# A change to a kernel

A Trainium2 kernel in raw Bass for eight cores. Each change is traced through the code before it is run; then its result is given, and at the end why.

## The inputs

From the reference program:

~~~python
kernel_name = 'mk_seq_preln_d1_jaxref_1024_35d2e1'
def setup_inputs(seed: int = 0):
    np.random.seed(seed)
    _w = jnp.asarray
    def _L0_attn_setup():
        import jax, jax.numpy as jnp
        import numpy as np
        EMBED = 1024
        N_HEAD = 16
        HEAD_DIM = EMBED // N_HEAD
        key = jax.random.key(seed)
        ks = jax.random.split(key, 9)
        def xavier(k, shape, fan_in, fan_out):
            bound = float(np.sqrt(6.0 / (fan_in + fan_out)))
            return jax.random.uniform(k, shape, jnp.float32, -bound, bound)
        x = jax.random.normal(ks[0], (4, 2048, EMBED), jnp.float32)
        wq = xavier(ks[1], (N_HEAD, EMBED, HEAD_DIM), EMBED, HEAD_DIM)
        wk = xavier(ks[2], (N_HEAD, EMBED, HEAD_DIM), EMBED, HEAD_DIM)
        wv = xavier(ks[3], (N_HEAD, EMBED, HEAD_DIM), EMBED, HEAD_DIM)
        bq = jnp.zeros((N_HEAD, 1, HEAD_DIM), jnp.float32)
        bk = jnp.zeros((N_HEAD, 1, HEAD_DIM), jnp.float32)
        bv = jnp.zeros((N_HEAD, 1, HEAD_DIM), jnp.float32)
        bnd = 1.0 / float(np.sqrt(EMBED))
        wo = jax.random.uniform(ks[4], (EMBED, EMBED), jnp.float32, -bnd, bnd)
        bo = jax.random.uniform(ks[5], (EMBED,), jnp.float32, -bnd, bnd)
        return {'x': x, 'wq': wq, 'bq': bq, 'wk': wk, 'bk': bk, 'wv': wv, 'bv': bv, 'wo': wo, 'bo': bo}
    _L0_attn_in = _L0_attn_setup()
    def _L0_ffn_setup():
        import jax, jax.numpy as jnp
        import numpy as np
        D_IN, D_HID = (1024, 4096)
        def _ternary(key, shape):
            return jax.random.randint(key, shape, -1, 2).astype(jnp.float32)
        def _tlin(x, w, s):
            return jnp.einsum('bsi,oi->bso', x, w) * s
        key = jax.random.key(seed)
        ks = jax.random.split(key, 12)
        inv = lambda fan: 1.0 / np.sqrt(fan).astype(np.float32)
        return {'x': jax.random.normal(ks[0], (4, 2048, D_IN), dtype=jnp.float32), 'w1_w': _ternary(ks[1], (D_HID, D_IN)), 'w1_s': jax.random.uniform(ks[2], (D_HID,), dtype=jnp.float32) * inv(D_IN), 'w2_w': _ternary(ks[3], (D_HID, D_IN)), 'w2_s': jax.random.uniform(ks[4], (D_HID,), dtype=jnp.float32) * inv(D_IN), 'h1_w': _ternary(ks[5], (D_HID, D_HID)), 'h1_s': jax.random.uniform(ks[6], (D_HID,), dtype=jnp.float32) * inv(D_HID), 'h2_w': _ternary(ks[7], (D_HID, D_HID)), 'h2_s': jax.random.uniform(ks[8], (D_HID,), dtype=jnp.float32) * inv(D_HID), 'w3_w': _ternary(ks[9], (D_IN, D_HID)), 'w3_s': jax.random.uniform(ks[10], (D_IN,), dtype=jnp.float32) * inv(D_HID)}
    _L0_ffn_in = _L0_ffn_setup()
    _d = {
        "L0_attn_x": _L0_attn_in["x"],
        "L0_attn_wq": _L0_attn_in["wq"],
        "L0_attn_bq": _L0_attn_in["bq"],
        "L0_attn_wk": _L0_attn_in["wk"],
        "L0_attn_bk": _L0_attn_in["bk"],
        "L0_attn_wv": _L0_attn_in["wv"],
        "L0_attn_bv": _L0_attn_in["bv"],
        "L0_attn_wo": _L0_attn_in["wo"],
        "L0_attn_bo": _L0_attn_in["bo"],
        "L0_ffn_w1_w": _L0_ffn_in["w1_w"],
        "L0_ffn_w1_s": _L0_ffn_in["w1_s"],
        "L0_ffn_w2_w": _L0_ffn_in["w2_w"],
        "L0_ffn_w2_s": _L0_ffn_in["w2_s"],
        "L0_ffn_h1_w": _L0_ffn_in["h1_w"],
        "L0_ffn_h1_s": _L0_ffn_in["h1_s"],
        "L0_ffn_h2_w": _L0_ffn_in["h2_w"],
        "L0_ffn_h2_s": _L0_ffn_in["h2_s"],
        "L0_ffn_w3_w": _L0_ffn_in["w3_w"],
        "L0_ffn_w3_s": _L0_ffn_in["w3_s"],
    }
    _x0 = _d["L0_attn_x"]
    _d["L0_attn_x"] = jax.random.normal(jax.random.fold_in(jax.random.key(seed), 1), (8, 2048, 1024), dtype=_x0.dtype)
    del _x0
    return _d
~~~

## The kernel

This version passes the check below. Parts that the changes do not touch are left out, as marked.

~~~python
import itertools
import numpy as np
from contextlib import ExitStack
import concourse.bass as bass
import concourse.mybir as mybir
from concourse.bass_utils import run_bass_kernel_spmd
F32 = mybir.dt.float32
BF16 = mybir.dt.bfloat16
AF = mybir.ActivationFunctionType
ALU = mybir.AluOpType
AX = mybir.AxisListType
B, S, D, H, E, HID = 8, 2048, 1024, 16, 64, 4096
KD = D // 128
KH = HID // 128
NPAIR = H // 2
TC = S // 128
QS = float(8.0 ** -0.5)
LN_EPS = 1e-5
THALF = S // 2
ARENA_SIZE = 211968
NBOTH = 5
UNITS = ([(j, h) for j in range(NBOTH) for h in range(2)] + [(j, 0) for j in range(NBOTH, 8)]
         + [(j, 1) for j in range(NBOTH, 8)])
# ... lines 24 to 26 left out
NPB = 8
KSTEP = 60
OSTART = 32 * (8 + NBOTH) + 12
OASTART = 380
VLAG = 4
VRUN = 4
TURN = 0.3
def side_items():
    out = []
    def window(a, b, *part):
        out.extend((x, a, b) for x in part)
    for j in range(1, 8):
        both = j <= NBOTH
        window(KSTEP * (j - 1), KSTEP * j - 4,
               *([("q", j - 1, 1)] if both else []), ("k", j, 0),
               *([("nq", j - 1, 1)] if both else []), ("k", j, 1), ("nk", j, 0), ("q", j, 0),
               ("nk", j, 1), *([("v", 2 * j - 2), ("v", 2 * j - 1)] if j <= 4 else []), ("nq", j, 0))
    window(7 * KSTEP, OSTART - 10, ("q", NBOTH, 1))
    for j in range(NBOTH, 7):
# ... lines 46 to 55 stand in the diff
    jobs, users, left, came = {}, {}, {}, {}
    def job(name, eng, us, after, prio, lag):
        jobs[name] = (eng, us, prio, lag)
        left[name] = len(after)
        came[name] = 0.0
        for a in after:
            users.setdefault(a, []).append(name)
    for c in range(TC):
        g = [i for i, (a, b) in enumerate(GROUPS) if a <= c < b][0]
        job(("x", c), "in", 0.0, [], 0, 0.0)
        job(("bn", c), "DVE", 1.6, [("x", c)], (2, c), 0.0)
        job(("nz", c), "ACT", 1.19, [("nw", g)] + ([("tr", c - 4)] if c >= 4 else []), (1, c), 0.1)
        job(("tr", c), "PE", 0.55, [("nz", c)] + ([("kt", c - 2)] if c >= 2 else []), (0, c), 0.2)
        job(("kt", c), "ACT", 0.97, [("tr", c)], (1, c), 0.1)
        job(("v", c), "PE", 1.74, [("kt", c), ("wv", 0)] + ([("kv", c - 2)] if c >= 2 else []), (3, c), 0.2)
# ... lines 71 to 76 left out
    for x, (w, blk) in enumerate((("k", 0), ("q", 0), ("k", 1), ("q", 1), ("k", 2), ("k", 3))):
        after = [("kt", 4 * blk + 3)] + ([("kq", x - 1 if x == 5 else x - 2)] if x >= 2 else [])
        job(("qk", x), "PE", 1.74, after, (0, 50 + x), 0.2)
# ... lines 80 to 91 left out
    while ("fm", 2) not in begun:
# ... lines 93 to 103 left out
        for e in ready:
            can = [n for n in ready[e] if n[1] == nextc.get(n[0], 0)]
            if can and busy[e] <= now + 1e-9:
# ... lines 107 to 112 left out
                for u in users.get(n, []):
# ... lines 114 to 122 left out
def pe_pick(ready, rank, val, now):
    best = None
    for n in ready:
        if n[0] == "S":
# ... lines 127 to 138 left out
def timetable(side, norms, late_values):
# ... lines 140 to 142 left out
    def job(name, eng, us, after, prio, lag=None):
        after = [a for a in after if a is not None]
        eng_of[name], took[name], left[name], rank[name] = eng, us, len(after), prio
        late[name] = {"PE": 0.27, "ACT": 0.08, "DVE": 0.1, "SP": 2.3}[eng] if lag is None else lag
        users.setdefault(name, [])
        for a in after:
# ... lines 149 to 152 left out
    for it in range(NS):
        I, c = divmod(it, TC)
        j, qb = BLOCKS[I]
        h = qb // 2
        after = [("E", it - 2) if it >= 2 else None]
        if it % 32 == 0 and (j or h):
            after += [("F", at[("q", j, h)])] + ([("F", at[("k", j, 1)])] if j and not h else [])
        job(("S", it), "PE", 0.216, after, (0, 0))
        after = [("S", it)] + ([("V", it - NPB, 0), ("V", it - NPB, 1)] if it >= NPB else [])
        if it % 32 == 0:
            after += [("M", x) for x in (norms.index(("nq", j, h)), norms.index(("nk", j, 1))) if x >= 3]
        job(("E", it), "ACT", 1.1, after, (1, it))
        after = [("E", it)] + ([("C", I - 1)] if c == 0 and I else [])
        if I == 0 and c in late_values:
            after += [("vk", c)]
        if c == 0 and j == 4 and h == 0:
            after += [("F", at[("v", 7)])]
        for o in range(2):
            job(("V", it, o), "PE", 0.216, after, (1, it + VLAG))
        if c == TC - 1 and I < NB - 1:
            job(("C", I), "DVE", 1.4, [("V", it, 0), ("V", it, 1), ("D", I - 2) if I >= 2 else None], (0, 0))
            job(("DR", I), "SP", 1.1, [("C", I), ("RC", I - 1) if I else None], (0, it), 4.5)
            job(("RC", I), "DVE", 0.25, [("DR", I)], (1, 0))
            job(("DB", I), "SP", 4.5, [("RC", I), ("D", I - 1) if I else None], (0, it), 6.5)
            job(("D", I), "DVE", 1.4, [("DB", I)], (2, 0))
    total, done = {}, {}
    for x, a, b in side:
        total[a] = total.get(a, 0) + 2 * rounds_of(x) + 6
    for x, (item, a, b) in enumerate(side):
        kind, nr = item[0], rounds_of(item)
        free = ("F", x - 1) if x else None
        want = done.get(a, 0)
        done[a] = want + 2 * nr + 6
        if kind == "l":
            job(("R", x, 0), "PE", 1.0, [free, ("ST", KD - 1)], (1, a))
            job(("F", x), "DVE", 2.2, [("R", x, 0)], (1, 0))
            job(("VA", item[1]), "DVE", 1.0, [("F", x)], (1, 0))
            continue
        for r in range(2 * nr):
            after = ([free] if x else [("vk", c) for c in late_values]) if r == 0 else [("R", x, r - 1)] if r == nr else []
            if kind in ("nk", "nq") and r == 0:
# ... lines 194 to 199 stand in the diff
        last = [("R", x, 2 * nr - 1)]
        if kind in ("q", "k"):
            n = norms.index(("n" + kind,) + item[1:])
            job(("F", x), "DVE", 1.3, last, (1, 0))
# ... lines 204 to 210 stand in the diff
            job(("F", x), "DVE", 1.3, last, (1, 0))
            job(("M", n), "DVE", 0.5, [("F", x)], (1, 0))
        else:
            m = item[1]
            job(("F", x), "DVE", 1.5, last + ([("ST", m - 1)] if m else []), (1, 0))
            job(("ST", m), "DVE", 4.2 if m else 2.8, [("F", x)], (3, 0))
            for y in (2 * m, 2 * m + 1):
                job(("X", y), "SP", 0.6, [("F", x)], (1, y), 4.0)
    for y in range(16):
        job(("A", y), "DVE", 1.4, [("RS", 0)], (4, y))
    job(("RT", 0), "ACT", 2.4, [("VA", 0), ("VA", 1)], (0, 0), 0.2)
    job(("RS", 0), "DVE", 4.8, [("RT", 0)], (1, 0))
    engines = ("PE", "ACT", "DVE", "SP")
    ready = {e: [] for e in engines}
# ... lines 225 to 232 left out
    while n_left:
        for t, n in [y for y in soon if y[0] <= now + 1e-9]:
            soon.remove((t, n))
            if n in gate:
                held.add(n)
# ... lines 238 to 240 left out
        for e in engines:
            while ready[e] and busy[e] <= now + 1e-9:
# ... lines 243 to 249 left out
                if pick[0] == "S":
# ... lines 251 to 281 left out
def build_nc():
    nc = bass.Bass("TRN2", target_bir_lowering=False)
    xst = nc.dram_tensor("xst", [128, KD * S], F32, kind="ExternalInput").ap()
    xtm_d = nc.dram_tensor("xtm", [TC, 128, D], F32, kind="ExternalInput").ap()
# ... lines 286 to 291 left out
    bv_d = nc.dram_tensor("bvr", [128, D], F32, kind="ExternalInput").ap()
    bo_d = nc.dram_tensor("bo", [128, 8], F32, kind="ExternalInput").ap()
    w1_d = nc.dram_tensor("w1", [KH, 128, KD * 128], F32, kind="ExternalInput").ap()
    w2_d = nc.dram_tensor("w2", [KH, 128, KD * 128], F32, kind="ExternalInput").ap()
    h1_d = nc.dram_tensor("h1", [KH, 128, KH * 128], F32, kind="ExternalInput").ap()
    h2_d = nc.dram_tensor("h2", [KH, 128, KH * 128], F32, kind="ExternalInput").ap()
    w3_d = nc.dram_tensor("w3", [KD, 128, KH * 128], F32, kind="ExternalInput").ap()
# ... lines 299 to 302 left out
    s3_d = nc.dram_tensor("s3", [128, KD], F32, kind="ExternalInput").ap()
    out_fm = nc.dram_tensor("out_fm", [128, KD * S], F32, kind="ExternalOutput").ap()
    x2hbm = nc.dram_tensor("x2hbm", [128, KD * S], F32, kind="Internal").ap()
    xn1d = nc.dram_tensor("xn1d", [128, KD * THALF], BF16, kind="Internal").ap()
# ... lines 307 to 311 left out
    bo_sb = nc.alloc_sbuf_tensor("bo_sb", [128, 8], F32)[:]
# ... lines 313 to 316 left out
    s3_sb = nc.alloc_sbuf_tensor("s3_sb", [128, KD], F32)[:]
# ... lines 318 to 321 left out
    q_sb = at("q_sb", 0, NPAIR * S, BF16)
    k_sb = at("k_sb", 32768, NPAIR * S, BF16)
    v_sb = at("v_sb", 65536, TC * NPAIR * 192, BF16)
    wv_sb = at("wv_sb", 114688, 8192, BF16)
    wo_sb = at("wo_sb", 114688, 8192, BF16)
# ... lines 327 to 380 left out
    with es:
        s_v = es.enter_context(nc.semaphore("s_v"))
# ... lines 383 to 390 left out
        idx_of = {it_: x for x, it_ in enumerate(items)}
        norms = [("nq", 0, 0), ("nk", 0, 0), ("nk", 0, 1)] + [x for x in items if x[0] in ("nq", "nk")]
        norm_no = {x: i for i, x in enumerate(norms)}
        pf_before = [sum(1 for y in items[:x] if y[0] != "o") for x in range(len(items) + 1)]
# ... lines 395 to 397 left out
        for p in itertools.chain(*steps["PE"]):
            if p[0] == "V":
                seen[p[1]] = seen.get(p[1], 0) + 1
# ... lines 401 to 426 left out
        def wkey(w, j, h):
            return ("q4", j) if w == "q" and h == 1 and NBOTH <= j <= 6 else (w, j)
# ... lines 429 to 436 left out
        def x2p(b, m):
            if b < 2:
                return x2a[b][:, m * 512:(m + 1) * 512]
            return x2b[2 * (b - 2) + m // 4][:, (m % 4) * 512:(m % 4 + 1) * 512]
        sem = {}
        for nm in ("x0", "x1", "x2", "x3", "x4", "x5", "x6", "x7", "bqk", "bv", "cst", "id", "on",
# ... lines 443 to 445 left out
                   "scx", "exp", "rnd", "ev", "pd", "ab", "pf", "da", "rc", "db", "dc", "ml",
                   "xr0", "xr1", "xr2", "xr3", "x2e", "st0", "st1", "va", "lnx", "rl", "xn0",
# ... lines 448 to 451 left out
        NP3 = KD // 2
# ... lines 453 to 488 left out
        def landed(p, name):
# ... lines 490 to 507 left out
        with nc.psum_tensor("ps_f", [128, 4096], F32) as ps_f:
# ... lines 509 to 514 left out
            def pbank(b):
                return ps_f[:, b * 512:(b + 1) * 512]
            with nc.Block() as blk:
                def xres_slot(x):
                    if x < 16:
                        return x2p(x % 2, x // 2), "xa", 16
                    if x < 24:
                        return xearly[:, (x - 16) * 512:(x - 15) * 512], "xe%d" % (x - 16), 1
                    if x < 28:
                        return xres[:, (x - 24) * 512:(x - 23) * 512], "xr%d" % (x - 24), 1
                    return xlast[:, (x - 28) * 512:(x - 27) * 512], "xl%d" % (x - 28), 1
                def xres_load(g, x):
                    b, m = (x % 2, x // 2) if x < 16 else (2 + (x - 16) // 8, x % 8)
                    dst, landed, _ = xres_slot(x)
                    g.dma_start(dst, xst[:, m * S + b * 512: m * S + (b + 1) * 512]
                                ).then_inc(sem[landed], 16)
                @blk.gpsimd
                def _(g):
# ... lines 533 to 553 left out
                    loads = []
                    for w, j, b in wloads[4:]:
# ... lines 556 to 559 left out
                        loads.append((done_at[u - 1] if u else -1, w, j, u, y))
                        content[b] = (w, j)
                    v_done = done_at[idx_of[("v", 7)]]
                    first_wo = min(I for I in sent_at if sent_at[I] >= v_done)
                    for p in range(8):
                        loads.append((sent_at[first_wo + p], "o", p, 0, first_wo + p))
                    for x in range(16):
                        y = 4 * 4 + x // 3
                        loads.append((sent_at[y], "x", x, 0, y))
                    loads.sort(key=lambda y: y[0])
                    for at_, w, j, u, y in loads:
                        if w == "o" and j == 0:
                            g.wait_ge(sem["pd"], idx_of[("v", 7)] + 1)
                            g.wait_ge(sem["vp"], TC)
                        elif u:
                            g.wait_ge(sem["pd"], u)
                        elif w == "x":
                            if j == 0:
                                g.wait_ge(sem["rnd"], 2 * TC * 16)
                        elif w != "o":
                            g.wait_ge(sem["qp"], 6)
                        if y is not None:
                            g.wait_ge(sem["dc"], 32 * (y + 1))
                        if w == "o":
                            g.dma_start(wo_sb[:, j * 1024:(j + 1) * 1024], wo_d[:, j * 1024:(j + 1) * 1024]
                                        ).then_inc(sem["wo"], 16)
                        elif w == "x":
                            xres_load(g, j)
                        else:
                            load_w(w, j)
# ... lines 590 to 596 stand in the diff
                    def load_x(c):
                        if c >= 8:
                            sy.wait_ge(sem["xt"], c - 7)
                        sy.dma_start(xin(c), xtm_d[c]).then_inc(sem["x%d" % (c % 8)], 16)
                    for c in range(3):
                        load_x(c)
                    for c in range(3, TC):
                        d = c - (3 if c < 6 else 4)
                        sy.wait_ge(sem["x%d" % (d % 8)], 16 * (d // 8 + 1))
                        load_x(c)
                        if c == 5:
                            sy.dma_start(bqs, bq_d).then_inc(sem["bqk"], 16)
                            sy.dma_start(bks, bk_d).then_inc(sem["bqk"], 16)
                        elif c == 9:
                            sy.dma_start(bvrep_sb, bv_d).then_inc(sem["bv"], 16)
                    for dst, src in ((ones_f, ones_c), (bo_sb, bo_d), (s1_sb, s1_d), (s2_sb, s2_d),
# ... lines 613 to 620 left out
                    def den_rep(I):
# ... lines 622 to 625 left out
                        if I >= 1:
                            sy.wait_ge(sem["ml"], 2 * I)
                        sy.dma_start(rb[0:64, :], dend[2 * I:2 * I + 1].partition_broadcast(64)
                                     ).then_inc(sem["dc"], 16)
                        sy.dma_start(rb[64:128, :], dend[2 * I + 1:2 * I + 2].partition_broadcast(64)
                                     ).then_inc(sem["dc"], 16)
                    def store_x2(m, b):
                        sy.wait_ge(sem["x2e"], 2 * m + b + 1)
                        sy.dma_start(x2hbm[:, m * S + b * 512: m * S + (b + 1) * 512],
                                     x2p(b, m)).then_inc(sem["st0"], 16)
# ... lines 636 to 645 left out
                    for x in range(16):
                        b, m = 2 + x // 8, x % 8
                        sy.wait_ge(sem["x2e"], 16 + x + 1)
                        sy.dma_start(x2hbm[:, m * S + b * 512: m * S + (b + 1) * 512],
                                     x2p(b, m)).then_inc(sem["st1"], 16)
                @blk.tensor
                def _(t):
                    def transposes(c):
# ... lines 654 to 659 left out
                        for k in range(KD):
# ... lines 661 to 665 left out
                    def first_qk(x):
# ... lines 667 to 673 left out
                        for k in range(KD):
                            ins = t.matmul(pbank(qk0_bank[x]),
# ... lines 676 to 678 left out
                                           start=(k == 0), stop=(k == KD - 1))
                        ins.then_inc(sem["qp"], 1)
                    def v_chunk(c):
# ... lines 682 to 686 left out
                        for k in range(KD):
                            ins = t.matmul(pbank(6 + c % 2),
# ... lines 689 to 691 left out
                                           start=(k == 0), stop=(k == KD - 1))
                        ins.then_inc(sem["vp"], 1)
                    def first_norm(x):
# ... lines 695 to 701 left out
                        for b in range(2):
                            ins = t.matmul(pbank(4 + b), ones_bf,
# ... lines 704 to 715 left out
                    def scores(it):
# ... lines 717 to 721 left out
                        elif it % 32 == 0:
                            need = [("q", j, qb // 2)] + ([("k", j, 1)] if j else [])
                            t.wait_ge(sem["pf"], max(pf_before[idx_of[y] + 1] for y in need))
# ... lines 725 to 727 left out
                        for hh in range(2):
                            p0 = hh * 64
                            ins = t.matmul(
                                pbank(2 * (it % 2) + hh),
                                k_sb[p0:p0 + 64, j * S + c * 128: j * S + (c + 1) * 128],
                                q_sb[p0:p0 + 64, j * S + qb * 512: j * S + (qb + 1) * 512],
# ... lines 734 to 736 left out
                    def values(a, o):
# ... lines 738 to 750 left out
                        if c == 0 and j == 4:
                            t.wait_ge(sem["vone"], 2)
                            t.wait_ge(sem["pf"], pf_before[idx_of[("v", 7)] + 1])
                        ins = None
                        for p0 in (0, 64):
                            hh = (p0 // 64) ^ o
                            v0 = vbase(c, j) + hh * 64
                            ins = t.matmul(
                                pbank(4 + hh), v_sb[p0:p0 + 64, v0:v0 + 128],
                                pbuf[p0:p0 + 64, (a % NPB) * 1024 + hh * 512:(a % NPB) * 1024 + (hh + 1) * 512],
# ... lines 761 to 763 left out
                    def banks_free(x):
                        if x == 0:
                            t.wait_ge(sem["vev"], TC)
                        elif items[x - 1][0] == "o":
                            t.wait_ge(sem["x2e"], 2 * items[x - 1][1] + 2)
                        else:
                            t.wait_ge(sem["pf"], pf_before[x])
                    def side_operands(item, u, p0, k):
                        kind = item[0]
                        if kind in ("q", "k"):
                            b, val = wbuf[wkey(*item)]
                            h = item[2]
                            return (wqk[p0:p0 + 64, b * 1024 + k * 128: b * 1024 + (k + 1) * 128],
                                    xnh[h][p0:p0 + 64, k * 1024 + u * 512: k * 1024 + (u + 1) * 512])
                        if kind == "v":
                            c = 2 * item[1] + u
# ... lines 780 to 785 stand in the diff
                            return (wo_sb[p0:p0 + 64, m * 1024 + k * 128: m * 1024 + (k + 1) * 128],
                                    q_sb[p0:p0 + 64, k * S + u * 512: k * S + (u + 1) * 512])
                        return (ones_bf[p0:p0 + 64, :],
                                q2buf[norm_no[item] % 2][p0:p0 + 64, u * 512:(u + 1) * 512])
                    def side_round(x, r):
                        item = items[x]
                        kind = item[0]
                        if kind == "l":
                            banks_free(x)
                            t.wait_ge(sem["acc1"], 2 * (item[1] + 1))
                            t.wait_ge(sem["cst"], 16 * 7)
                            t.matmul(pbank(6), ones_f, lnacc[0][:, item[1] * 1024: item[1] * 1024 + 512],
                                     start=True, stop=True)
                            t.matmul(pbank(7), ones_f, lnacc[0][:, item[1] * 1024 + 512: item[1] * 1024 + 1024],
                                     start=True, stop=True).then_inc(sem["pd"], 1)
                            return
                        nr = rounds_of(item)
                        if r == 0:
                            banks_free(x)
                            if kind in ("q", "k"):
                                b, val = wbuf[wkey(*item)]
                                t.wait_ge(sem["wb%d" % b], val)
                            elif kind == "v":
                                t.wait_ge(sem["wv1"], 16)
# ... lines 810 to 815 stand in the diff
                                t.wait_ge(sem["sq"], norm_no[item] + 1)
                        second = r >= nr
                        if r == nr:
                            t.wait_ge(sem["ab"], x + 1)
                        k = r % nr
                        ins = None
                        for p0 in (0, 64):
                            u = (p0 // 64) ^ (1 if second else 0)
                            lhs, rhs = side_operands(item, u, p0, k)
                            ins = t.matmul(pbank(6 + u), lhs, rhs, start=(k == 0 and not second),
                                           stop=(k == nr - 1 and second))
                        if r == nr - 1:
                            ins.then_inc(sem["ab"], 1)
                        elif r == 2 * nr - 1:
                            ins.then_inc(sem["pd"], 1)
# ... lines 831 to 840 left out
                def _(sc):
# ... lines 842 to 859 left out
                    def keep_qk(x):
# ... lines 861 to 863 left out
                        sc.activation((q_sb if w == "q" else k_sb)[:, blk_ * 512:(blk_ + 1) * 512],
                                      pbank(qk0_bank[x]), AF.Identity, scale=QS,
# ... lines 866 to 892 left out
                def unit_bank(x):
                    return x - 8 if 8 <= x < 12 else (6, 7, 4, 5)[x % 4]
# ... lines 895 to 907 left out
                def ln1_square(sc, x):
                    b, m = 2 + x // 8, x % 8
                    sc.wait_ge(sem["x2e"], 16 + x + 1)
# ... lines 911 to 914 left out
                    sc.activation(sqt[:, (x % 2) * 512:(x % 2 + 1) * 512], x2p(b, m), AF.Square
                                  ).then_inc(sem["sqa"], 1)
                def ln_mean_var(v, h, b, p0, p1, done_sem):
                    mb = lnm[h][:, b * 512:(b + 1) * 512]
                    vb = lnv[h][:, b * 512:(b + 1) * 512]
                    vop(v, "tensor_scalar_mul", mb, p0, 1.0 / D)
                    vop(v, "tensor_mul", vb, mb, mb)
                    v.wait_ge(s_v, n["v"])
                    v.scalar_tensor_tensor(vb, p1, 1.0 / D, vb, ALU.mult, ALU.subtract).then_inc(done_sem, 1)
                def ln_newton(v, h, ue, y):
                    vop(v, "tensor_mul", ue, ue, y)
                    vop(v, "tensor_mul", ue, ue, y)
                    vop(v, "tensor_scalar", ue, ue, -0.5, 1.5, ALU.mult, ALU.add)
                    vop(v, "tensor_mul", y, y, ue)
                def ln_apply(v, h, m, b, x, done_sem):
                    tmp = lntmp[h][:, (x % 2) * 512:(x % 2 + 1) * 512]
                    vop(v, "tensor_sub", tmp, x2p(2 * h + b, m), lnm[h][:, b * 512:(b + 1) * 512])
# ... lines 932 to 935 left out
                def _(v):
# ... lines 937 to 951 left out
                    def newton(g):
# ... lines 953 to 959 left out
                        v.tensor_scalar(nwt[:, r], nwt[:, r], -0.5, 1.5, ALU.mult, ALU.add
# ... lines 961 to 966 left out
                    def keep_v(c):
# ... lines 968 to 970 left out
                        v.tensor_add(v_out(c, 0),
                                     pbank(6 + c % 2).rearrange("p (j t e) -> p j t e", t=2, e=64),
                                     bvrep_sb[:, 0:512].rearrange("p (j t e) -> p j t e", t=2, e=64)
                                     ).then_inc(sem["vev"], 1)
                    def squares(y):
                        x = norm_no[y]
                        kind, j, h = y
                        if x >= 5:
                            v.wait_ge(sem["pd"], idx_of[norms[x - 2]] + 1)
                        elif x >= 2:
                            v.wait_ge(sem["n"], x - 1)
                        src = (q_sb if kind == "nq" else k_sb)[:, j * S + h * 1024: j * S + (h + 1) * 1024]
                        v.tensor_mul(q2buf[x % 2], src, src).then_inc(sem["sq"], 1)
                    def guard(y):
                        kind, j, h = y
                        x = norm_no[y]
                        if kind == "nk" and h == 1:
                            v.tensor_max(kmx[:, j:j + 1], nmx[:, norm_no[("nk", j, 0)]:norm_no[("nk", j, 0)] + 1],
                                         nmx[:, x:x + 1]).then_inc(sem["km"], 1)
                        for hq in range(2):
                            xq, xk = norm_no[("nq", j, hq)], norm_no[("nk", j, 1)]
                            if max(xq, xk) == x:
                                u = units.index((j, hq))
                                v.wait_ge(sem["km"], j + 1)
                                v.tensor_scalar(cneg[:, u:u + 1], nmx[:, xq:xq + 1], kmx[:, j:j + 1], -0.505,
                                                ALU.add, ALU.mult).then_inc(sem["cn"], 1)
# ... lines 997 to 1022 left out
                    def keep_block(I):
                        v.wait_ge(sem["rnd"], 2 * TC * (I + 1))
                        if I >= 2:
                            v.wait_ge(sem["ml"], 2 * (I - 1))
                        v.tensor_copy(sE[I % 2], pbank(4)).then_inc(sem["ev"], 1)
                        v.tensor_copy(sO[I % 2], pbank(5)).then_inc(sem["ev"], 1)
# ... lines 1029 to 1031 left out
                    def divide(I):
                        j, qb = blocks[I]
                        o = j * S + qb * 512
                        v.wait_ge(sem["dc"], 32 * (I + 1))
                        v.tensor_mul(q_sb[0:64, o:o + 512], sE[I % 2][0:64, :], rb[0:64, :]).then_inc(sem["ml"], 1)
                        v.tensor_mul(q_sb[64:128, o:o + 512], sO[I % 2][64:128, :], rb[64:128, :]).then_inc(sem["ml"], 1)
                    def finish(x):
                        item = items[x]
                        kind = item[0]
                        v.wait_ge(sem["pd"], x + 1)
                        if kind in ("q", "k"):
                            kind, j, h = item
                            dst, bias = (q_sb, bqs) if kind == "q" else (k_sb, bks)
                            o = j * S + h * 1024
                            v.tensor_scalar(dst[:, o:o + 1024], ps_f[:, 3072:4096], QS, bias[:, j:j + 1],
                                            ALU.mult, ALU.add).then_inc(sem["pf"], 1)
                        elif kind == "v":
                            ins = None
                            for u in range(2):
                                ins = v.tensor_add(
                                    v_out(2 * item[1] + u, 1),
                                    pbank(6 + u).rearrange("p (j t e) -> p j t e", t=2, e=64),
                                    bvrep_sb[:, 512:1024].rearrange("p (j t e) -> p j t e", t=2, e=64))
                            ins.then_inc(sem["pf"], 1)
                        elif kind == "oa":
                            m = item[1]
                            if m == 0:
                                v.wait_ge(sem["xa"], 16 * 16)
                            v.scalar_tensor_tensor(x2p(0, m), pbank(6), bo_sb[:, m:m + 1], x2p(0, m),
# ... lines 1061 to 1066 stand in the diff
                            for b in range(2):
                                v.tensor_add(x2p(b, m), pbank(6 + b), x2p(b, m)).then_inc(sem["x2e"], 1)
                        elif kind == "l":
                            ln_mean_var(v, 0, item[1], pbank(6), pbank(7), sem["pf"])
                        else:
                            v.reduce_max(nmx[:, norm_no[item]:norm_no[item] + 1], ps_f[:, 3072:4096], axis=AX.X
                                         ).then_inc(sem["pf"], 1)
                    def x2_sums(m):
                        for b in range(2):
                            v.wait_ge(sem["x2e"], 2 * m + b + 1)
                            sa = lnacc[0][:, b * 1024: b * 1024 + 512]
                            qa = lnacc[0][:, b * 1024 + 512: b * 1024 + 1024]
                            if m == 0:
                                vop(v, "tensor_copy", sa, x2p(b, m))
                                vop(v, "tensor_mul", qa, x2p(b, m), x2p(b, m))
                                continue
                            tmp = lnm[0][:, b * 512:(b + 1) * 512]
                            vop(v, "tensor_mul", tmp, x2p(b, m), x2p(b, m))
                            v.wait_ge(s_v, n["v"])
                            if m < KD - 1:
                                vop(v, "tensor_add", sa, sa, x2p(b, m))
                                vop(v, "tensor_add", qa, qa, tmp)
                            else:
                                v.tensor_add(sa, sa, x2p(b, m)).then_inc(sem["acc1"], 1)
                                v.tensor_add(qa, qa, tmp).then_inc(sem["acc1"], 1)
                    def apply0(y):
                        ln_apply(v, 0, y // 2, y % 2, y, sem["xn0"])
                    late = [y for it in range(NS - 4, NS) for kind, y in steps["DVE"][it] if kind == "A"]
                    v.wait_ge(sem["cst"], 16 * 7)
                    for it in range(NS):
                        for kind, y in steps["DVE"][it]:
                            if kind == "A" and y in late or kind == "D" and y == NB - 2:
# ... lines 1099 to 1105 left out
                            elif kind == "D":
# ... lines 1107 to 1109 left out
                            elif kind == "Q":
                                made = (norms[y][0][1],) + norms[y][1:]
                                v.wait_ge(sem["pf"], pf_before[idx_of[made] + 1])
                                squares(norms[y])
                            elif kind == "M":
                                v.wait_ge(sem["pf"], pf_before[idx_of[norms[y]] + 1])
# ... lines 1116 to 1118 left out
                            elif kind == "VA":
                                v.wait_ge(sem["pf"], pf_before[idx_of[("l", y)] + 1])
# ... lines 1121 to 1123 left out
                                v.tensor_scalar_add(vb, vb, LN_EPS).then_inc(sem["va"], 1)
                            elif kind == "RS":
                                v.wait_ge(sem["rl"], 1)
                                ln_newton(v, 0, lntmp2[0], lnv[0])
                            else:
                                apply0(y)
                    keep_block(NB - 1)
                    divide(NB - 2)
                    for y in late[:1]:
                        apply0(y)
                    recip(NB - 1)
                    for y in late[1:4]:
                        apply0(y)
                    def unit(x):
# ... lines 1138 to 1143 stand in the diff
                    rest = late[4:]
                    for x in range(16):
                        if x == 12:
                            v.wait_ge(sem["st0"], 16 * 16)
# ... lines 1148 to 1157 stand in the diff
                    t.matmul(pbank(pb), ones_f, lnacc[1][:, b * 1024: b * 1024 + 512],
                             start=True, stop=True)
                    t.matmul(pbank(pb + 1), ones_f, lnacc[1][:, b * 1024 + 512: b * 1024 + 1024],
# ... lines 1161 to 1174 stand in the diff
                    t.wait_ge(sem["ml"], 2 * (NB - 2))
                    for x in range(2):
                        project(x, 0, NPAIR - 1)
                    t.wait_ge(sem["exp"], NS)
                    for x in range(8, 12):
                        project(x, 0, NPAIR - 1)
                    t.wait_ge(sem["ml"], 2 * (NB - 1))
                    for x in range(2):
                        project(x, NPAIR - 1, NPAIR)
                    for x in range(2, 8):
                        if x == 2:
                            t.wait_ge(sem["ev"], 2 * NB)
                        elif x >= 4:
                            t.wait_ge(sem["x2e"], 16 + x - 3)
                        project(x, 0, NPAIR)
                    t.wait_ge(sem["ml"], 2 * NB)
                    for x in range(8, 12):
                        project(x, NPAIR - 1, NPAIR)
                    for x in range(12, 16):
                        t.wait_ge(sem["x2e"], 16 + x - 7)
                        project(x, 0, NPAIR)
                @blk.gpsimd
                def _(g):
# ... lines 1198 to 1233 left out
                    def unit_sum(x):
                        b, m = x // 8, x % 8
                        sa = lnacc[1][:, b * 1024: b * 1024 + 512]
                        g.wait_ge(sem["x2e"], 16 + x + 1)
                        if m >= 1:
                            g.wait_ge(sem["sa1"], x)
                            g.tensor_add(sa, sa, x2p(2 + b, m)).then_inc(sem["sa1"], 1)
                        else:
                            g.tensor_copy(sa, x2p(2 + b, m)).then_inc(sem["sa1"], 1)
                    for hf in range(2):
# ... lines 1244 to 1252 left out
                        if hf == 0:
# ... lines 1254 to 1256 left out
                            g.wait_ge(sem["ml"], 2 * (NB - 1))
                            g.wait_ge(sem["dc"], 32 * NB)
# ... lines 1259 to 1265 left out
                        for q in range(4, 4 * NP):
# ... lines 1267 to 1271 left out
                            elif 32 <= q < 40 and q % 2 == 0:
                                if q == 32 and hf == 0:
                                    g.wait_ge(sem["x2e"], 32)
# ... lines 1275 to 1283 left out
                def _(sy):
                    sy.wait_ge(sem["ln1"], 16)
                    sy.dma_start(xn1d, mats[8]).then_inc(sem["xsp"], 16)
                    for lay, hf, mi, fr, nxt, gb in stages:
# ... lines 1288 to 1305 left out
                        elif lay == "w3":
                            xo = fr[1]
                            pieces = (("12", 0, 1), ("21", 1, 0), ("22", 1, 1), ("11", 0, 0))
                            def load_x2(i, w, r, nn):
                                o = (i + r * NP3) * S + hf * 1024 + nn * 512
# ... lines 1311 to 1322 left out
                            for i in range(NP3):
                                for w, r, nn in pieces:
                                    sy.wait_ge(sem["b" + w], gb + i + 1)
                                    o = (i + r * NP3) * S + hf * 1024 + nn * 512
# ... lines 1327 to 1334 left out
                def _(t):
# ... lines 1336 to 1345 left out
                    for lay, hf, mi, fr, nxt, gb in stages:
                        if lay == "w12":
                            for q in range(2 * NP):
                                c = hf * 2 * NP + q
                                if hf == 0 and q == 0:
                                    t.wait_ge(sem["xn0"], 16)
                                    t.wait_ge(sem["x2e"], 16 + 12)
                                elif hf == 0 and q == 1:
                                    t.wait_ge(sem["x2e"], 32)
# ... lines 1355 to 1359 left out
                                for second in range(2):
# ... lines 1361 to 1371 left out
                                    for k in range(KD):
                                        for nn in range(2):
                                            ins = t.matmul(
# ... lines 1375 to 1377 left out
                                                start=(k == 0), stop=(k == KD - 1))
# ... lines 1379 to 1381 left out
                        lb = bound({"h2": "h1", "w3": "h2"}.get(lay), hf)
                        for i in range(np_):
# ... lines 1384 to 1411 left out
                            t.wait_ge(sem["top%d" % (g % 2)], landed(g, "top"))
# ... lines 1413 to 1416 left out
                            t.wait_ge(sem["bot%d" % (g % 2)], landed(g, "bot"))
# ... lines 1418 to 1431 left out
                def _(sc):
                    sc.wait_ge(sem["ml"], 2 * NB)
# ... lines 1434 to 1496 left out
                def _(v):
                    def wait_top(g):
                        v.wait_ge(sem["top%d" % (g % 2)], landed(g, "top"))
                    def wait_bot(g):
                        v.wait_ge(sem["bot%d" % (g % 2)], landed(g, "bot"))
# ... lines 1502 to 1521 left out
                    for lay, hf, mi, fr, nxt, gb in stages:
                        if lay == "w12":
                            for q in range(2 * NP):
# ... lines 1525 to 1532 left out
                                if hf == 0 and 2 <= q < 4:
                                    v.wait_ge(sem["l1"], q - 1)
                                    pb = 2 if q == 3 else 6
                                    ln_mean_var(v, 1, q - 2, pbank(pb), pbank(pb + 1), sem["l1r"])
# ... lines 1537 to 1588 left out
                        for i in range(np_):
# ... lines 1590 to 1612 left out
                            if lay == "w3":
# ... lines 1614 to 1618 left out
                                v.scalar_tensor_tensor(
                                    ostg[xo][:, 512:1024], bank(g, "Y"), s3_sb[:, i:i + 1],
                                    x2r[xo][:, 512:1024], ALU.mult, ALU.add).then_inc(sem["b12"], 1)
# ... lines 1622 to 1625 left out
                                v.scalar_tensor_tensor(
                                    ostg[xo][:, 1024:1536], bank(g, "Z"),
                                    s3_sb[:, i + NP3:i + NP3 + 1],
                                    x2r[xo][:, 1024:1536], ALU.mult, ALU.add).then_inc(sem["b21"], 1)
# ... lines 1630 to 1646 left out
                            if lay == "w3":
# ... lines 1648 to 1651 left out
                                v.scalar_tensor_tensor(
                                    ostg[xo][:, 1536:2048], c2buf, s3_sb[:, i + NP3:i + NP3 + 1],
                                    x2r[xo][:, 1536:2048], ALU.mult, ALU.add).then_inc(sem["b22"], 1)
# ... lines 1655 to 1664 left out
                            if lay == "w3":
# ... lines 1666 to 1669 left out
                                v.scalar_tensor_tensor(
                                    ostg[xo][:, 0:512], c1buf, s3_sb[:, i:i + 1],
                                    x2r[xo][:, 0:512], ALU.mult, ALU.add).then_inc(sem["b11"], 1)
# ... lines 1673 to 1687 left out
def kernel(**inputs):
    ins = inputs
# ... lines 1690 to 1696 left out
    wq_m = np.asarray(ins["L0_attn_wq"], np.float32).transpose(1, 0, 2).reshape(D, D)
    wk_m = np.asarray(ins["L0_attn_wk"], np.float32).transpose(1, 0, 2).reshape(D, D)
    wv_m = np.asarray(ins["L0_attn_wv"], np.float32).transpose(1, 0, 2).reshape(D, D)
    wq_st = np.ascontiguousarray(
        wq_m.reshape(KD, 128, NPAIR, 128).transpose(1, 2, 0, 3).reshape(128, 8192))
    wk_st = np.ascontiguousarray(
        wk_m.reshape(KD, 128, NPAIR, 128).transpose(1, 2, 0, 3).reshape(128, 8192))
    wv_st = np.ascontiguousarray(
        wv_m.reshape(KD, 128, D).transpose(1, 0, 2).reshape(128, 8192))
    woT = np.ascontiguousarray(np.asarray(ins["L0_attn_wo"], np.float32).T)
    wo_st = np.ascontiguousarray(
        woT.reshape(KD, 128, KD, 128).transpose(1, 2, 0, 3).reshape(128, 8192))
    bq_st = np.ascontiguousarray(
        np.asarray(ins["L0_attn_bq"], np.float32).reshape(NPAIR, 2, 64)
        .transpose(1, 2, 0).reshape(128, NPAIR))
    bk_st = np.ascontiguousarray(
        np.asarray(ins["L0_attn_bk"], np.float32).reshape(NPAIR, 2, 64)
        .transpose(1, 2, 0).reshape(128, NPAIR))
    bv_st = np.ascontiguousarray(
        np.broadcast_to(np.asarray(ins["L0_attn_bv"], np.float32).reshape(1, D), (128, D)))
    bo_st = np.ascontiguousarray(np.asarray(ins["L0_attn_bo"], np.float32).reshape(KD, 128).T)
# ... lines 1718 to 1726 left out
    s3_st = np.ascontiguousarray(np.asarray(ins["L0_ffn_w3_s"], np.float32).reshape(KD, 128).T)
    nc = build_nc()
    in_maps = []
    for c in range(B):
        xc = np.ascontiguousarray(
            x[c].T.reshape(KD, 128, S).transpose(1, 0, 2).reshape(128, KD * S))
        in_maps.append({
            "xst": xc, "xtm": np.ascontiguousarray(x[c]).reshape(TC, 128, D), "wq": wq_st, "wk": wk_st, "wv": wv_st, "wo": wo_st,
# ... lines 1735 to 1738 left out
    res = run_bass_kernel_spmd(nc, in_maps, core_ids=list(range(B)))
    outs = []
    for c in range(B):
        o = np.asarray(res.results[c]["out_fm"], np.float32)
        outs.append(o.reshape(128, KD, S).transpose(1, 0, 2).reshape(D, S).T)
    return np.ascontiguousarray(np.stack(outs, 0))
~~~

## The check

Each version is built for the chip and then run in the instruction-level simulator with its race detector on. The run must end, and the outputs must be finite and agree with the reference within bounds. A version can fail by a data race, a semaphore race, a deadlock, NaN or inf, wrong values, a read of memory that it has not written, or a refusal by the build. The simulator fills memory that was never written with NaN and refuses most reads of bytes that still belong to an earlier tile.

## Change 1, to the kernel above

~~~diff
--- before.py
+++ after.py
@@ -46,10 +46,11 @@
         window(7 * KSTEP, OSTART - 10, ("q", j + 1, 1), ("nq", j, 1))
     window(7 * KSTEP, OSTART - 10, ("nq", 7, 1))
     window(OASTART, OSTART - 10, *[("oa", m) for m in range(KD)])
+    window(OSTART - 10, OSTART + 12, *[("ob", m) for m in range(0, KD, 2)])
     window(OSTART, OSTART + 40, *[("o", m) for m in range(KD)], ("l", 0), ("l", 1))
     return out
 def rounds_of(item):
-    return {"nk": 1, "nq": 1, "oa": NBOTH, "o": NPAIR - NBOTH}.get(item[0], KD)
+    return {"nk": 1, "nq": 1, "oa": NBOTH, "ob": NBOTH, "o": NPAIR - NBOTH}.get(item[0], KD)
 GROUPS = tuple((a, a + 2) for a in range(0, TC, 2))
 LANDS = (5, 9, 11.5, 13.2, 15.5, 18, 20.5, 22.5, 25, 27, 29, 31, 33, 36, 39, 42, 44)
 def input_order():
@@ -194,6 +195,8 @@
                 after += [("Q", norms.index(item))]
             if kind == "oa" and r == 0:
                 after += [("D", 4 * NBOTH - 3)]
+            if kind == "ob" and r == 0:
+                after += [("D", 4 * NBOTH - 1)]
             if kind == "o" and r == 0:
                 after += [("D", 2 * (8 + NBOTH) - 1)]
             job(("R", x, r), "PE", 0.216, after, (1, a + (b - a) * (want + r + 3) / total[a]))
@@ -204,7 +207,7 @@
             job(("Q", n), "DVE", 0.75, [("F", x)] + ([("R", at[norms[n - 2]], 1)] if n >= 5 else []), (2, 0))
         elif kind == "v":
             job(("F", x), "DVE", 1.4, last, (1, 0))
-        elif kind == "oa":
+        elif kind in ("oa", "ob"):
             job(("F", x), "DVE", 1.5, last, (1, 0))
         elif kind in ("nq", "nk"):
             n = norms.index(item)
@@ -590,7 +593,7 @@
                     g.wait_ge(sem["pd"], idx_of[("q", 7, 1)] + 1)
                     for x in range(16, 32):
                         if x % 2 == 0:
-                            g.wait_ge(sem["dc"], 32 * (23 + (x - 16) // 2 - 1))
+                            g.wait_ge(sem["dc"], 32 * (22 + (x - 16) // 4 if x < 24 else 23 + (x - 16) // 2 - 1))
                         xres_load(g, x)
                 @blk.sync
                 def _(sy):
@@ -780,6 +783,10 @@
                             return (xnh[c // 8][p0:p0 + 64, k * 1024 + (c % 8) * 128:
                                                 k * 1024 + (c % 8 + 1) * 128],
                                     wv_sb[p0:p0 + 64, k * 1024 + 512: k * 1024 + 1024])
+                        if kind == "ob":
+                            m = item[1] + u
+                            return (wo_sb[p0:p0 + 64, m * 1024 + k * 128: m * 1024 + (k + 1) * 128],
+                                    q_sb[p0:p0 + 64, k * S + 1024: k * S + 1536])
                         if kind in ("oa", "o"):
                             m = item[1]
                             k += NBOTH if kind == "o" else 0
@@ -810,6 +817,8 @@
                             elif kind == "oa":
                                 t.wait_ge(sem["wo"], 16 * 8)
                                 t.wait_ge(sem["ml"], 2 * (4 * NBOTH - 2))
+                            elif kind == "ob":
+                                t.wait_ge(sem["ml"], 2 * 4 * NBOTH)
                             elif kind == "o":
                                 t.wait_ge(sem["ml"], 4 * (8 + NBOTH))
                             else:
@@ -1061,6 +1070,15 @@
                                                    ALU.add, ALU.add)
                             v.scalar_tensor_tensor(x2p(1, m), pbank(7), bo_sb[:, m:m + 1], x2p(1, m),
                                                    ALU.add, ALU.add).then_inc(sem["pf"], 1)
+                        elif kind == "ob":
+                            ins = None
+                            for u in range(2):
+                                m = item[1] + u
+                                res, landed, loads = xres_slot(16 + m)
+                                v.wait_ge(sem[landed], 16 * loads)
+                                ins = v.scalar_tensor_tensor(res, pbank(6 + u), bo_sb[:, m:m + 1], res,
+                                                             ALU.add, ALU.add)
+                            ins.then_inc(sem["pf"], 1)
                         elif kind == "o":
                             m = item[1]
                             v.wait_ge(sem["pf"], pf_before[idx_of[("oa", m)] + 1])
@@ -1138,6 +1156,10 @@
                         b, m = 2 + x // 8, x % 8
                         res, landed, loads = xres_slot(16 + x)
                         v.wait_ge(sem["wp"], x + 1)
+                        if x < 8:
+                            v.wait_ge(sem["pf"], pf_before[idx_of[("ob", m - m % 2)] + 1])
+                            v.tensor_add(x2p(b, m), pbank(unit_bank(x)), res).then_inc(sem["x2e"], 1)
+                            return
                         v.wait_ge(sem[landed], 16 * loads)
                         v.scalar_tensor_tensor(x2p(b, m), pbank(unit_bank(x)), bo_sb[:, m:m + 1], res,
                                                ALU.add, ALU.add).then_inc(sem["x2e"], 1)
@@ -1148,10 +1170,11 @@
                         unit(x)
                         if x == 5:
                             divide(NB - 1)
-                        elif x % 2 and rest:
+                        elif x % 2 and rest and x < 11:
                             apply0(rest.pop(0))
-                    for y in rest:
-                        apply0(y)
+                        elif x == 11:
+                            for y in rest:
+                                apply0(y)
                 def ln1_sums(t, b, pb):
                     t.wait_ge(sem["acc1"], 4 + 8 * (b + 1))
                     t.wait_ge(sem["sa1"], 8 * (b + 1))
@@ -1161,14 +1184,17 @@
                              start=True, stop=True).then_inc(sem["l1"], 1)
                 @blk.tensor
                 def _(t):
+                    def first_pair(x):
+                        return NBOTH if x < 8 else 0
                     def project(x, j0, j1):
                         b, m = 2 + x // 8, x % 8
                         ins = None
+                        j0 = max(j0, first_pair(x))
                         for j in range(j0, j1):
                             ins = t.matmul(pbank(unit_bank(x)),
                                            wo_sb[:, m * 1024 + j * 128: m * 1024 + (j + 1) * 128],
                                            q_sb[:, j * S + b * 512: j * S + (b + 1) * 512],
-                                           start=(j == 0), stop=(j == NPAIR - 1))
+                                           start=(j == first_pair(x)), stop=(j == NPAIR - 1))
                         if j1 == NPAIR:
                             ins.then_inc(sem["wp"], 1)
                     t.wait_ge(sem["pf"], pf_before[len(items)])
~~~

### Trace

1. Hunks in order.
 - `side_items`: four items `("ob", m)`, m = 0, 2, 4, 6, placed after the `oa` items and before the `o` items. `rounds_of` gives 5.
 - `timetable`: round 0 of `ob` follows `("D", 4 * NBOTH - 1)`, which is D 19. Its F takes the `oa` branch.
 - Pool queue: the `dc` thresholds for loads x = 16..23 change.
 - `side_operands`: `ob` reads `wo_sb` block m + u and `q_sb` columns 1024:1536 of pair k.
 - `side_round`: `ob` waits `ml` for 40.
 - `finish`: `ob` adds banks 6 and 7 and the bias into `xres_slot(16 + m)`, with one `pf` increment.
 - `unit`: for x < 8 the sum is bank plus `res`, after a `pf` wait.
 - Tail loop: the remaining `apply0` calls all run at x = 11.
 - `project`: for x < 8 it starts at pair 5.

2. Arithmetic of the split. `unit(x)` for x = 0..7 has b = 2 and m = x, so its columns are 1024:1536 of each pair. The `ob` operand is `q_sb[..., k * S + 1024: k * S + 1536]` with k = r % 5, so pairs 0..4. `project` then has `j0 = max(j0, 5)`. For x = 0 the calls are (0, 7), giving j = 5, 6 with start at 5, and (7, 8), giving j = 7 with stop. For x = 2..7 the call (0, 8) gives 5, 6, 7. For x = 8..15, `first_pair` is 0 and the sum is as before. Pairs 0..4 and 5..7 make eight, each once. The bias is added only in `finish`, and x is already in `res`, so nothing is counted twice.

3. Is each half contraction covered in `side_round`? In rounds 0..4, p0 = 0 gives u = 0 (bank 6, weights m) and p0 = 64 gives u = 1 (bank 7, weights m + 1). In rounds 5..9, `second` flips u, so rows 0..63 go to bank 7 and rows 64..127 to bank 6. Each bank gets ten products with start only at k = 0 of the first half. The Trainium skill's PSUM page says `first_mm` clears the bank's bits and later matmuls add; bank 6 is started by the first product into it and bank 7 likewise. Two row tiles meeting in one bank across the flip are separated by `t.wait_ge(sem["ab"], x + 1)` at r == 5, and `ob` increments `ab` at r == 4. The `l` items, which do not increment `ab`, stay last, so the count x + 1 holds for `o` too.

4. Are the `q_sb` bytes divided before `ob` reads them? `divide(I)` increments `ml` twice. `UNITS` begins (0,0), (0,1), ... (4,1), two blocks each, so blocks 0..19 are pairs 0..4, and qb = 2 of pair 4 is I = 18. `ml` >= 40 means divides 0..19 are done. `wo_sb` is awaited by the preceding `oa` item through `wo` >= 128, earlier on the same PE queue in item order. Closed.

5. Counts of `pf`. `pf_before` counts every item that is not `o`, and `ob` adds one each, matching the single increment on the second instruction. `banks_free` for the next `ob`, and for `("o", 0)`, takes the `pf` branch, so banks 6 and 7 are read before they are overwritten. VectorE is strict FIFO, so the second instruction's increment follows the first. `unit` waits `pf_before[idx_of[("ob", m - m % 2)] + 1]`: m = 3 maps to ("ob", 2), m = 7 to ("ob", 6), all existing keys. That also orders the same-engine read of `res` after its write.

6. Who writes `res` first? `xres_slot(16 + m)` for m = 0..7 is `xearly` slot m with semaphore `xe0`..`xe7` and one load. `finish` waits `sem[landed]` for 16 on each u. The landing wait dropped from `unit` is thus carried through `pf`. The operands are one PSUM tensor, one SBUF tensor, a column of `bo_sb` (loaded before `cst`, awaited at the head of the DVE loop), all starting at partition 0: legal. `tensor_add` with one PSUM input is legal as well.

7. Can DVE block in `finish` on a load that itself needs DVE? New thresholds: x = 16 and 18 need 32 * 22, x = 20 and 22 need 32 * 23, x = 24 needs 32 * 26, rising as before. `dc` 736 needs block 22's reciprocal, earlier on the DVE queue. The timetable gives `ob` only D 19, so is a hang possible? Block 22 ends at iteration 367. The `oa` window begins at 380, and `oa` m = 0 already waits for all sixteen `xa` loads, the last of which waits `dc` for 32 * 22 (y = 21). Every `ob` follows all eight `oa` in the chain `("F", x - 1)`, with its window opening at 418. So blocks 21 and 22 are long since replicated if the items keep near their windows; the window start enters only the priority of their jobs. The Pool queue's other wait, `pd` past ("q", 7, 1), is for an item before `oa`.

8. Do the earlier loads hit a former occupant of `xearly`? Load 16 already started at 32 * 22; loads 18..23 now start at 22 or 23 instead of 23..25. The unchanged `pd` wait puts them after the last q projection. `xearly` takes 8 * 512 * 4 = 16384 bytes, the size of one half of `xnh`; its address is left out. No printed line shows an occupant that only the old `dc` steps protected.

9. Tail order. `rest` is popped at x = 1, 3, 7, 9, skipped at 5 for `divide(NB - 1)`, and emptied at 11. No `apply0` is lost, and the order is the same, so `xn0` still reaches 16. All reads of blocks 0 and 1 by `apply0` now precede unit 12, which is at least as safe against reuse. PE units 12..15 wait `x2e` for at least 16 + 5, met by unit 4, so no cycle with `apply0` arises.

10. PE at the tail: the wait for `pf_before[len(items)]` includes all `ob` finishes and those of the `l` items, which come last, so `project(0)` may take bank 6 and `project(1)` bank 7. The longer side list shifts items late in the loop; `late` is recomputed from `steps`, and slices of it tolerate any length.

11. Weighing. The sums, banks, `ml`, `ab`, `pf` and `xe` counts agree. The riskiest access is the earlier load into `xearly`, closed as far as printed by the `pd` wait on ("q", 7, 1); next is the DVE wait for it, closed by the chain behind `oa`. The forecast is a pass, with residual risk in the unseen address and the schedule.

Verdict before the run: it passes the check (chance of passing: 80 in 100).

### Result

The version passed the check. It also gave the right result on a Trainium2 chip.

## Why change 1 passed

A near version failed with a data race:

~~~text
RaceCondition: Single-core race (core 0)
READ(x2a0_66) without proper synchronization with prior op WRITE(x2b3_71) which is DVE instruction #548, but this READ is only synchronized with DVE instructions through #546.
Prior Instruction I-10895 : DVE TensorScalarPtr out=[dt.float32@x2b3_71_set+1024:[[2048, 128], [1, 512]]] in=[dt.float32@ps_f_set+2048:[[4096, 128], [1, 512]], dt.float32@bo_sb_set+6:[[8, 128], [1, 1]], dt.float32@xlast_63_set+1024:[[2048, 128], [1, 512]]] op0=AluOpType.add reverse0=False op1=AluOpType.add reverse1=False apply_transpose=False is_tensor_scalar_addr=False is_scalar_tensor_tensor=True is_tensor_tensor_scan=False negate_second_output=False  update:S[a_x2e]++1
[cut]
~~~

From that version to this one:

~~~diff
--- before.py
+++ after.py
@@ -1171,8 +1171,9 @@
                         if x == 5:
                             divide(NB - 1)
-                        elif x % 2 and rest:
+                        elif x % 2 and rest and x < 11:
                             apply0(rest.pop(0))
-                    for y in rest:
-                        apply0(y)
+                        elif x == 11:
+                            for y in rest:
+                                apply0(y)
                 def ln1_sums(t, b, pb):
                     t.wait_ge(sem["acc1"], 4 + 8 * (b + 1))
~~~

The easiest place to break is the DVE tail. `unit(x)` for x = 12..15 writes `x2b[3]`, and `if x == 12: v.wait_ge(sem["st0"], 16 * 16)` shows that this memory still holds data of block 0 until it is stored. The near message confirms the overlap: the write is unit 14 (bank 4, `bo_sb` column 6, `xlast` slot 2, `x2b3` at +1024), and the conflicting read is of `x2a0`. The reader is not printed, but the repair moves nothing except `apply0` calls, and the `tensor_sub` of an `apply0` with even y reads `x2p(0, m)`.

The `st0` wait covers the stores, not these DVE reads. In the near version one entry of `rest` went out after each odd unit except 5, so five by x = 11, and any others came after unit 13 or later. Such a read is synchronised only through #546 while the write is #548, and in program order it takes overwritten bytes.

Here `elif x == 11:` with `for y in rest:` empties the list before unit 12. The kernel before the change had the near version's loop and passed; likely its `rest` was short enough that no entry left after unit 11 read overwritten bytes, and the `ob` finishes pushed more `apply0` calls into `late`. That length is not printed. The rule, read before reuse, comes from the code and the message.

The trace in hindsight. The forecast was right. Step 9 decided it: "All reads of blocks 0 and 1 by `apply0` now precede unit 12". It gave this as "at least as safe against reuse"; the near run shows that, with the `ob` items, the order is required. Step 11 ranked the `xearly` load as riskiest and did not name the tail. Two details are loose, and neither bears on the result. Step 1 says that the thresholds for loads 16..23 change, but loads 16 and 17 stay at 32 * 22, as step 8 has it. In step 9 "met by unit 4" holds for unit 12 alone; units 13..15 wait for units 5 to 7, which still come before unit 11.

Steps 8 and 9 rested partly on left-out lines: the address of `xearly`, and the increment of `xn0` in `ln_apply`. The result settles, for this build, the doubts on a hang in step 7 and on the occupant in step 8.

To carry over. When added work moves deferred reads later in a tail that reuses their buffer, count how many can still be pending at the first overwrite, and check that all of them are issued before it and covered by a wait or an explicit drain; a wait on the buffer's DMA stores does not cover such deferred reads by the engine itself.
